# A change to a kernel

A Trainium2 kernel in raw Bass. Each change is traced through the code before it is run; then its result is given, and at the end why.

## The inputs

From the reference program:

~~~python
kernel_name = 'mk_conv_seq_d2_conv_nhwc512_r2_5fb94e'
~~~

The reference program's inputs, by name, type and shape:

~~~text
x: float32 [4, 32, 32, 256]
L0_conv_ln_g: float32 [256]
L0_conv_ln_b: float32 [256]
L0_conv_wq: float32 [256, 256]
L0_conv_bq: float32 [256]
L0_conv_wv: float32 [256, 256]
L0_conv_bv: float32 [256]
L0_conv_dw_w: float32 [256, 1, 7, 7]
L0_conv_dw_b: float32 [256]
L0_conv_pw_w: float32 [2, 256, 1, 1]
L0_conv_mq_w: float32 [256, 256]
L0_conv_mq_b: float32 [256]
L0_conv_mk_w: float32 [256, 256]
L0_conv_mk_b: float32 [256]
L0_conv_mv_w: float32 [256, 256]
L0_conv_mv_b: float32 [256]
L0_conv_mo_w: float32 [256, 256]
L0_conv_mo_b: float32 [256]
L0_conv_mlp_w: float32 [256, 256]
L0_conv_mlp_b: float32 [256]
L1_conv_w_theta: float32 [256, 32]
L1_conv_b_theta: float32 [32]
L1_conv_w_phi: float32 [256, 32]
L1_conv_b_phi: float32 [32]
L1_conv_w_g: float32 [256, 128]
L1_conv_b_g: float32 [128]
L1_conv_w_o: float32 [128, 256]
L1_conv_b_o: float32 [256]
L1_conv_sigma: float32 []
~~~

## The kernel

This version passes the check below. Parts that the changes do not touch are left out, as marked.

~~~python
from contextlib import ExitStack
import numpy as np
import concourse.bass as bass
from concourse import mybir
F32 = mybir.dt.float32
F32R = mybir.dt.float32r
I32 = mybir.dt.int32
ALU = mybir.AluOpType
ACT = mybir.ActivationFunctionType
AX = mybir.AxisListType
P = 128
B, H, W, C = 4, 32, 32, 256
HW = H * W
NT = HW // P
CB = C // P
R, KS = 2, 7
HG_, WG_ = H // R, W // R
S_ = HG_ * WG_
NH = 8
HD = C // NH
HQ = P // HD
NHG = NH // HQ
NJ = HW // C
C8, C2 = C // 8, C // 2
# ... lines 25 to 42 left out
    for st in range(2):
# ... lines 44 to 48 left out
    def __init__(self, sem, per, unit=1):
        self.sem, self.per, self.unit = sem, per, unit
    def at(self, b, n):
        assert 1 <= n <= self.per
        return (b * self.per + n) * self.unit
class Use:
    def __init__(self, tile, filled, drained, earlier):
        self.tile, self.filled, self.drained = tile, filled, drained
        self.empty, self.full, self.done = earlier, earlier + 1, earlier + 1
class Ring:
    def __init__(self, tiles, filled, drained, order):
        self.order = order
# ... lines 61 to 64 left out
    def use(self, *key):
        return self.uses[key]
# ... lines 67 to 71 left out
    at = UNITS * b + s - back
# ... lines 73 to 78 left out
def in_front(b, s, stage):
    slots_of = FRONT_SLOTS_OF_1 if b == 0 else FRONT_SLOTS
    return b + 1 < B and slots_of.get(stage) == s
def dense_order():
    order = [("qimg", 0, cb, jp) for cb in range(CB) for jp in range(2)]
# ... lines 84 to 86 left out
    for b, s in slots():
        n, m, mm = b + 1, b - 1, b - 2
        cur, post, fin = b < B, 0 <= m < B, 0 <= mm < B
        if unit_of(b, s, 1):
            order += [("mxt", *unit_of(b, s, 1))]
        if b == 0 and s == 0:
            order += [("vh", b)]
# ... lines 94 to 102 stand in the diff
            order += [("vh", b)] * cur
        if s == 3:
            order += ([("z", m, 1, jp) for jp in range(2)] + [("tp", m, 0)]) * post
# ... lines 106 to 135 left out
    m, mm = B - 1, B - 2
# ... lines 137 to 145 left out
    order = []
    for b, s in slots():
        for half in range(2):
# ... lines 149 to 154 left out
    order = []
# ... lines 156 to 163 left out
def build(nc, a, out):
    x_rows = a["x"].rearrange("b h w c -> b (h w) c")
# ... lines 166 to 168 left out
    with ctx:
# ... lines 170 to 188 left out
        mob_all = sb("mob_all", [P, C])
# ... lines 190 to 196 left out
        bth_c, bph_c, bg_c = cols[:, 0, 18:19], cols[:, 0, 19:20], cols[:, 0, 20:21]
# ... lines 198 to 206 left out
        corners = sb("corners", [P, 2, 2, 2 * C])
# ... lines 208 to 210 left out
        samp = sb("samp", [P, CB, C])
        pos = sb("pos", [P, 4])
        base = sb("base", [P, 4])
        rows = sb("rows", [P, 2])
# ... lines 215 to 217 left out
        corner_w = sb("corner_w", [P, 2, 2, 2])
        q_parts = sb("q_parts", [P, 2, NHG, HALF], F32R)
        k_parts = cstack[:, 0].rearrange("p k r x -> p (k r x)")[:, 0:2 * NHG * S_].rearrange(
# ... lines 221 to 224 left out
        k_st = sb("k_st", [P, 2, HQ, NHG, S_], F32R)
        q_st = sb("q_st", [P, NH, HW], F32R)
        vh = sb("vh", [P, 2, C])
# ... lines 228 to 238 left out
        zt = sb("zt", [P, CB, HW])
        th_st = sb("th_st", [P, HW], F32R)
        ph_st = sb("ph_st", [P, S_], F32R)
        ph_pool = mx_t[2 * C8:3 * C8, 0, :].bitcast(F32)
        g_pool = sb("g_pool", [P, S_])
# ... lines 244 to 269 left out
        dense = ring_of("dense", ps_d, dense_order())
# ... lines 271 to 273 left out
        def signal(name, per, unit=1):
            return Signal(sem(name), per, unit)
# ... lines 276 to 279 left out
        minus_rows = sem("minus_rows")
        P_EPS, P_ROWS, P_TAPS, P_QPAD, P_QPAD1, P_ONES, P_CONV, P_BV = 1, 2, 3, 4, 5, 6, 11, 13
# ... lines 282 to 288 stand in the diff
        ln1_aggr = signal("ln1_aggr", NT)
        ln1_log = signal("ln1_log", 1)
        ln1_dev = signal("ln1_dev", 1)
        ln1_scaled = signal("ln1_scaled", NT)
# ... lines 293 to 295 left out
        pos_step = signal("pos_step", 5)
        row_done = signal("row_done", 2)
        ramp_step = signal("ramp_step", 6)
        corners_in = [signal(f"corners_in{st}", 2, 16) for st in range(2)]
# ... lines 300 to 308 stand in the diff
        rden_done = signal("rden_done", UNITS)
        ln2_stat = signal("ln2_stat", NT)
        ln2_aggr = signal("ln2_aggr", NT)
        ln2_log = signal("ln2_log", 2)
        ln2_dev = signal("ln2_dev", 2)
# ... lines 314 to 320 stand in the diff
        max1_in = signal("max1_in", 2, 16)
        rd1_step = signal("rd1_step", 2)
        out_stored = signal("out_stored", 2, 16)
# ... lines 324 to 346 left out
        for at, name in ((0, "bq"), (2, "bv"), (4, "mq_b"), (6, "mk_b"), (8, "ln_g"), (10, "ln_b"), (12, "dw_b")):
            for_conv.add(vec_rows[at:at + 2, 0, :], a["L0_conv_" + name].rearrange("(t p) -> t p", p=P))
        for_conv.add(vec_rows[14:18, 0, :], a["L0_conv_pw_w"].rearrange("o (t p) h w -> (o t) (h w p)", p=P))
        for row in range(3):
# ... lines 351 to 366 left out
        for row in range(3):
# ... lines 368 to 377 left out
        def q_parts_tile(b, half):
            return z[0].rearrange("p k j c -> p (k j c)").rearrange(
                "p (a g s) -> p a g s", a=2, g=NHG).bitcast(F32R) if b == 0 and half else q_parts[:]
# ... lines 381 to 388 left out
        def over_rows(row, n):
            return row[:].rearrange("p (a c) -> p a c", a=1).broadcast_to([P, n, C])
        def by_rows_of(ps):
            return ps.rearrange("p a s -> p (a s)").rearrange("p (q j) -> p j q", j=NJ)
# ... lines 393 to 397 left out
        def _(sp):
            def load_a(b):
                if b:
                    sp.wait_ge(xln_ready.sem, xln_ready.at(b - 1, NT))
                rows = x_rows[b].rearrange("(t p) c -> p t c", p=P)
                for half in range(2):
                    sp.dma_start(xa[:, half * NJ:(half + 1) * NJ], rows[:, half * NJ:(half + 1) * NJ]
                                 ).then_inc(xa_in[half].sem, 16)
            def load_z(b):
                if b >= 2:
                    sp.wait_ge(out_stored.sem, out_stored.at(b - 2, 2))
                elif b == 1:
                    for hg in range(NHG):
# ... lines 411 to 418 stand in the diff
                    sp.wait_ge(k.drained, k.done)
                if b == 0:
                    stack_planes(sp, b, cb, (0, 1))
                    return
                if b:
# ... lines 424 to 452 stand in the diff
                    for jp in range(2):
                        k = dense.use("o", b, cb, jp)
                        sp.wait_ge(k.drained, k.done)
                    sp.dma_start(rows[:, cb], z[b % 2][:, cb]).then_inc(out_stored.sem, 16)
            def slot(b, s):
                n, mm = b + 1, b - 2
                cur, front, fin = b < B, n < B, 0 <= mm < B
                if in_front(b, s, "qimg1"):
                    stack_conv(n, 0)
# ... lines 462 to 472 stand in the diff
                    stack_conv(n, 1)
                if s == 5 and front:
                    stack_q(n, 0)
                if in_front(b, s, "kh"):
# ... lines 477 to 480 left out
            sp.wait_ge(setup_pool, P_ROWS)
            for_conv.start(sp)
            for_rest.start(sp)
            stack_conv(0, 0)
            stack_conv(0, 1)
            load_a(1)
# ... lines 487 to 492 stand in the diff
                slot(b, s)
            store(B - 2)
            store(B - 1)
            sp.wait_ge(out_stored.sem, out_stored.at(B - 1, 2))
        @block.tensor
        def _(pe):
# ... lines 499 to 543 left out
            def read_by(ring, *key):
                k = ring.use(*key)
                pe.wait_ge(k.drained, k.done)
# ... lines 547 to 570 left out
            def offsets(b):
                ps = open_bank(dense, "off", b)
                pe.wait_ge(conv_done.sem, conv_done.at(b, 1))
                read_by(dense, "conv", b, 1)
                for st in range(2):
                    for kt in range(CB):
                        ins = pe.matmul(ps[:, 0, 2 * st:2 * st + 2], gel[:, kt, st * P:(st + 1) * P], pw_c[:, kt:4:2],
                                        start=kt == 0, stop=kt == 1)
                close_bank(ins, dense, "off", b)
# ... lines 580 to 586 left out
            def keys(b):
                ps = open_bank(dense, "kh", b)
                pe.wait_ge(samp_step.sem, samp_step.at(b, 8))
# ... lines 590 to 594 left out
            def value_rows(b):
                ps = open_bank(dense, "vh", b)
                for rb in range(2):
                    for st in range(2):
                        ins = pe.matmul(ps[:, rb, :], samp[:, st, rb * P:(rb + 1) * P], w_vh[:, st, :],
                                        start=st == 0, stop=st == 1)
# ... lines 601 to 610 stand in the diff
                                    k_st[0:96, b % 2, h, hg, :], start=True, stop=True)
# ... lines 612 to 618 left out
            def shifted(b, u, pr):
                hg, c0 = unit_at(u)
                if pr == 0:
                    pe.wait_ge(max_in[u % 2].sem, max_in[u % 2].at(b, 2 * (u // 2) + 2))
# ... lines 623 to 629 left out
            def values(b, u):
                hg, _ = unit_at(u)
# ... lines 632 to 655 left out
            def turn_rows(b, cb):
                for kt in range(CB):
                    ps = open_bank(dense, "znt", b, cb, kt)
                    if kt == 0:
                        pe.wait_ge(zn_done.sem, zn_done.at(b, (cb + 1) * NJ))
                    for j in range(NJ):
                        ins = pe.transpose(ps[:, j // 2, (j % 2) * P:(j % 2 + 1) * P],
                                           norm_tile(b, cb)[:, j, kt * P:(kt + 1) * P], ident)
                    close_bank(ins, dense, "znt", b, cb, kt)
# ... lines 665 to 686 left out
            def project1(b, name, w, lh):
                ps = open_bank(dense, name, b, lh)
                for kt in range(CB):
                    read_by(dense, "yt", b, lh, kt)
                    ins = pe.matmul(ps[:].rearrange("p a s -> p (a s)"), w[:, kt, :],
                                    turned_tile(b)[:, kt, lh * HALF:(lh + 1) * HALF], start=kt == 0, stop=kt == 1)
                close_bank(ins, dense, name, b, lh)
# ... lines 694 to 700 stand in the diff
                                    ph_st[0:96, :], start=True, stop=True)
# ... lines 702 to 723 left out
            def sums1(b):
# ... lines 725 to 727 left out
                for mt in range(2):
                    for q in range(4):
                        rows = turned_tile(b)[:, mt].rearrange("p (cb j q r) -> p q cb j r", cb=2, q=4, j=NJ)[:, q]
# ... lines 731 to 744 left out
            def slot(b, s):
                n, m, mm = b + 1, b - 1, b - 2
# ... lines 747 to 762 stand in the diff
                    mix1(mm, 1)
                if s == 0 and cur:
                    scores(b, s, 0)
                if s == 0 and b == 0:
# ... lines 767 to 774 stand in the diff
                    value_rows(b)
# ... lines 776 to 888 left out
        def drain(ins, ring, *key):
            ins.then_inc(ring.use(*key).drained, 1)
        @block.scalar
        def _(act):
# ... lines 893 to 907 left out
            def residual_deviation(b, cb):
                with_exp()
                rows = slice(cb * NJ, (cb + 1) * NJ)
# ... lines 911 to 913 left out
                act.activation(rs2[:, rows], rs2[:, rows], ACT.Exp, scale=-0.5).then_inc(ln2_dev.sem, 1)
            def conv_gelu(b, cb):
                with_gelu()
                if cb == 0:
                    k = dense.use("conv", b, cb)
                    act.wait_ge(k.drained, k.done)
                    act.activation(gel[:, cb, :], gel[:, cb, :], ACT.Gelu).then_inc(conv_done.sem, 1)
                else:
                    ps = await_bank(act, dense, "conv", b, cb)
                    drain(act.activation(gel[:, cb, :], ps[:, 0, :], ACT.Gelu, bias=dwb_c[:, cb:cb + 1]),
                          dense, "conv", b, cb)
            def offset_tanh(b):
                with_gelu()
                ps = await_bank(act, dense, "off", b)
# ... lines 928 to 939 stand in the diff
            def key_hi(b):
                ps = await_bank(act, dense, "kh", b)
                for hg in range(NHG):
                    ins = act.activation(k_parts[:, 0, hg, :], ps[:, hg, :], ACT.Identity, bias=bkh_c[:, hg:hg + 1])
                ins.then_inc(k_hi_done.sem, 1)
            def max_out(b, u):
                ps = await_bank(act, dense, "mxt", b, u)
                n = UNITS * b + u
                if n >= 2:
                    act.wait_ge(max_in[n % 2].sem, 32 * (n // 2))
# ... lines 950 to 966 left out
            def norm_turned(b, cb):
                for kt in range(CB):
                    ps = await_bank(act, dense, "znt", b, cb, kt)
                    drain(act.activation(turned_tile(b)[:, kt, cb * HALF:(cb + 1) * HALF], ps[:].rearrange("p a s -> p (a s)"),
                                         ACT.Identity, bias=lnb_c[:, kt:kt + 1], scale=lng_c[:, kt:kt + 1]),
                          dense, "znt", b, cb, kt)
            def mlp_gelu(b, cb):
                with_gelu()
                for jp in range(2):
                    ps = await_bank(act, dense, "mlp", b, cb, jp)
                    drain(act.activation(norm_tile(b, cb)[:, 2 * jp:2 * jp + 2, :], ps[:], ACT.Gelu), dense, "mlp", b, cb, jp)
            def output_turned(b, cb):
                for kt in range(CB):
                    ps = await_bank(act, dense, "yt", b, cb, kt)
                    drain(act.activation(
                        turned_tile(b)[:, kt, cb * HALF:(cb + 1) * HALF].rearrange("p (q j) -> p q j", j=NJ),
                        ps[:].rearrange("p a (c q) -> p q (a c)", c=2), ACT.Copy), dense, "yt", b, cb, kt)
            def theta_hi(b, lh):
# ... lines 985 to 990 stand in the diff
                    act.wait_ge(max1_in.sem, max1_in.at(b - 1, 2))
                act.activation(mx1_t[:, 0, :], ps[0:4, 0, :], ACT.Copy).then_inc(max1_hi.sem, 1)
            def exps1(b, lh):
                with_exp()
                await_bank(act, t_ring, "t1", b, lh)
                drain(act.activation(turned_tile(b)[:, :, lh * HALF:(lh + 1) * HALF],
                                     ps_t[:].rearrange("p (m a) s -> p m (a s)", m=2), ACT.Exp), t_ring, "t1", b, lh)
            def slot(b, s):
                n, m = b + 1, b - 1
                cur, front, post = b < B, n < B, 0 <= m < B
# ... lines 1001 to 1014 left out
                if s == 4 and post:
# ... lines 1016 to 1021 stand in the diff
                    row_deviation(n + 1)
# ... lines 1023 to 1035 left out
                    mlp_gelu(m, 1)
                if s == 5 and post:
# ... lines 1038 to 1043 stand in the diff
                if s == 7 and cur:
                    residual_deviation(b, 0)
            def tail(m):
# ... lines 1047 to 1058 left out
                theta_hi(m, 0)
                norm_turned(m, 1)
# ... lines 1061 to 1066 stand in the diff
            def setup_copy(dst, src):
                act.activation(dst, src, ACT.Copy).then_inc(setup_act, 1)
# ... lines 1069 to 1110 left out
        def _(dve):
# ... lines 1112 to 1135 left out
            def bias_row_parts():
                dve.wait_ge(bias_rows_done, 2)
                lo = 32
# ... lines 1139 to 1143 left out
            def row_stats(b, tiles=range(NT)):
                for t in tiles:
                    if t % NJ == 0:
                        dve.wait_ge(xa_in[t // NJ].sem, xa_in[t // NJ].at(b, 1))
                    dve.bn_stats(st1[:, t, :], xa[:, t, :]).then_inc(ln1_stat.sem, 1)
                if NT - 1 not in tiles:
                    return
                dve.wait_ge(ln1_stat.sem, ln1_stat.at(b, NT))
                for t in range(NT):
                    dve.bn_aggr(mv1[:, t, :], st1[:, t, :]).then_inc(ln1_aggr.sem, 1)
            def row_scale(b, tiles):
                if 0 in tiles:
                    dve.wait_ge(ln1_aggr.sem, ln1_aggr.at(b, NT))
                for t in tiles:
                    dve.scalar_tensor_tensor(xa[:, t, :], xa[:, t, :], mv1[:, t, 0:1], lng_all[:], ALU.subtract,
                                             ALU.mult).then_inc(ln1_scaled.sem, 1)
            def row_shift(b, tiles):
                dve.wait_ge(ln1_dev.sem, ln1_dev.at(b, 1))
                if b >= 2 and 0 in tiles:
                    for hg in range(NHG):
                        await_bank(dve, dense, "qh", 0 if b == 2 else b - 1, 1, hg)
                for t in tiles:
                    dve.wait_ge(ln1_scaled.sem, ln1_scaled.at(b, t + 1))
                    dve.scalar_tensor_tensor(xln_tile(b)[:, t, :], xa[:, t, :], rs1[:, t:t + 1], lnb_all[:],
                                             ALU.mult, ALU.add).then_inc(xln_ready.sem, 1)
# ... lines 1169 to 1185 left out
            def query_lo(b, half):
                for hg in range(NHG):
                    ps = await_bank(dve, dense, "qh", b, half, hg)
                    dve.wait_ge(q_hi_done.sem, q_hi_done.at(b, 2 * half + hg + 1))
                    parts = q_parts_tile(b, half)
# ... lines 1191 to 1193 left out
            def conv_out(b, cb):
                ps = await_bank(dve, dense, "conv", b, cb)
                drain(dve.tensor_scalar(gel[:, cb, :], ps[:, 0, :], dwb_c[:, cb:cb + 1], None, ALU.add),
                      dense, "conv", b, cb)
# ... lines 1198 to 1230 left out
            def sampled(b):
                for st in range(2):
                    dve.wait_ge(corners_in[st].sem, corners_in[st].at(b, 2))
                    if st == 0:
                        dve.wait_ge(ramp_step.sem, ramp_step.at(b, 6))
                    for n in range(4):
                        below, right = divmod(n, 2)
                        corner = corners[:, st, below, right * C:(right + 1) * C]
                        weight = corner_w[:, below, right, st:st + 1]
                        if n == 0:
                            ins = dve.tensor_scalar(samp[:, st, :], corner, weight, None, ALU.mult)
                        else:
                            dve.wait_ge(samp_step.sem, samp_step.at(b, 4 * st + n))
                            ins = dve.scalar_tensor_tensor(samp[:, st, :], corner, weight, samp[:, st, :], ALU.mult,
                                                           ALU.add)
                        ins.then_inc(samp_step.sem, 1)
# ... lines 1247 to 1255 left out
                drain(dve.tensor_tensor(vh[:], ps[:], over_rows(bvh_all, 2), ALU.add), dense, "vh", b)
            def maxima(b, u, half):
                await_bank(dve, s_ring, "s", b, u, half)
                if half == 0 and UNITS * b + u >= 2:
                    await_bank(dve, dense, "mxt", *divmod(UNITS * b + u - 2, UNITS))
                drain(dve.tensor_reduce(mx[:, u % 2, half, :], ps_s[:], AX.X, ALU.max), s_ring, "s", b, u, half)
            def maxima_lo(b, u):
                ps = await_bank(dve, dense, "mxt", b, u)
                dve.wait_ge(max_hi.sem, max_hi.at(b, u + 1))
                drain(dve.tensor_tensor(mx_t[32:32 + HQ, u % 2, :], ps[0:HQ, 0, :], mx_t[0:HQ, u % 2, :].bitcast(F32),
                                        ALU.subtract), dense, "mxt", b, u)
            def normalise(b, u):
                hg, c0 = unit_at(u)
                dve.wait_ge(rden_done.sem, rden_done.at(b, u + 1))
                if b == 0 and u == 0:
# ... lines 1271 to 1278 stand in the diff
                    drain(dve.tensor_tensor(part, ps[:], part, ALU.add), dense, "z", b, cb, jp)
                    k = dense.use("z", b, cb, jp)
                    dve.wait_ge(k.drained, k.done)
# ... lines 1282 to 1284 left out
                first, last = cb * NJ, (cb + 1) * NJ
                dve.wait_ge(ln2_stat.sem, ln2_stat.at(b, last))
                for n in range(first, last):
                    dve.bn_aggr(mv2[:, n, :], st2[:, n - first, :]).then_inc(ln2_aggr.sem, 1)
            def residual_norm(b, cb):
                dve.wait_ge(ln2_dev.sem, ln2_dev.at(b, cb + 1))
                if cb:
                    dve.wait_ge(y_done.sem, y_done.at(b, 2))
                elif b:
                    dve.wait_ge(y_done.sem, y_done.at(b - 1, 4))
                for j in range(NJ):
                    n = cb * NJ + j
                    dve.tensor_scalar(norm_tile(b, cb)[:, j, :], z[b % 2][:, cb, j, :], mv2[:, n, 0:1], rs2[:, n:n + 1],
                                      ALU.subtract, ALU.mult).then_inc(zn_done.sem, 1)
            def outputs(b, cb):
                for jp in range(2):
                    k = dense.use("mlp", b, cb, jp)
                    part = z[b % 2][:, cb, 2 * jp:2 * jp + 2, :]
                    dve.wait_ge(k.drained, k.done)
                    dve.tensor_tensor(part, part, norm_tile(b, cb)[:, 2 * jp:2 * jp + 2, :], ALU.add).then_inc(y_done.sem, 1)
            def pooled(src, dst):
                return dve.tensor_reduce(
                    dst.rearrange("p (y x) -> p y x", x=W // 2),
                    src.rearrange("p a s -> p (a s)").rearrange("p (y i x k) -> p y x i k", i=2, k=2, x=W // 2),
# ... lines 1309 to 1340 stand in the diff
            def maxima1_lo(b):
                ps = await_bank(dve, dense, "mxt1", b)
                dve.wait_ge(max1_hi.sem, max1_hi.at(b, 1))
                drain(dve.tensor_tensor(mx1_t[:, 1, :], ps[0:4, 0, :], mx1_t[:, 0, :].bitcast(F32), ALU.subtract),
                      dense, "mxt1", b)
            def g_projected(b):
                ps = await_bank(dve, dense, "gwo", b)
                drain(dve.tensor_tensor(gwo[:], ps[:], over_rows(bo_all, 2), ALU.add), dense, "gwo", b)
            def result_rows(b, cb):
                for jp in range(2):
                    ps = await_bank(dve, dense, "o", b, cb, jp)
                    for jj in range(2):
                        j = 2 * jp + jj
                        n = cb * NJ + j
                        part = z[b % 2][:, cb, j, :]
                        ins = dve.scalar_tensor_tensor(part, ps[:, jj, :], rd1[:, n:n + 1], part, ALU.mult, ALU.add)
                    drain(ins, dense, "o", b, cb, jp)
            def result(b):
                ps = await_bank(dve, dense, "den", b)
                drain(dve.transpose(rden1, ps[:, 0, :]), dense, "den", b)
                k = dense.use("den", b)
                dve.wait_ge(k.drained, k.done)
                dve.reciprocal(rd1[:], rden1[:, 0:S_:32]).then_inc(rd1_step.sem, 1)
                dve.wait_ge(rd1_step.sem, rd1_step.at(b, 1))
                dve.tensor_scalar(rd1[:], rd1[:], sigma[:], None, ALU.mult).then_inc(rd1_step.sem, 1)
                dve.wait_ge(rd1_step.sem, rd1_step.at(b, 2))
                result_rows(b, 0)
            def slot(b, s):
                n, m, mm = b + 1, b - 1, b - 2
                cur, front, post, fin = b < B, n < B, 0 <= m < B, 0 <= mm < B
                if unit_of(b, s, 1):
                    maxima_lo(*unit_of(b, s, 1))
                if in_front(b, s, "qh1"):
# ... lines 1374 to 1379 stand in the diff
                    positions(n)
                if unit_of(b, s, 3):
                    normalise(*unit_of(b, s, 3))
                if s == 0 and fin:
                    result(mm)
# ... lines 1385 to 1414 stand in the diff
                if s == 3 and post:
                    residual_norm(m, 1)
                if in_front(b, s, "off"):
# ... lines 1418 to 1434 stand in the diff
                    if b == 0:
# ... lines 1436 to 1442 stand in the diff
                normalise(m, UNITS - 3)
                result(m - 1)
# ... lines 1445 to 1449 left out
                residual_norm(m, 1)
                theta_phi(m, 0)
# ... lines 1452 to 1461 stand in the diff
                result(m)
                result_rows(m, 1)
            row_stats(0)
# ... lines 1465 to 1490 left out
            for b, s in slots():
                slot(b, s)
# ... lines 1493 to 1504 stand in the diff
                    if part == 0:
                        pool.wait_ge(max_hi.sem, max_hi.at(b, u + 1))
                    else:
                        k = dense.use("mxt", b, u)
                        pool.wait_ge(k.drained, k.done)
                    pool.dma_start(q_st[96 + part:97 + part, hg * HQ:(hg + 1) * HQ, c0:c0 + S_].bitcast(F32),
                                   mx_t[32 * part:32 * part + HQ, u % 2, :].bitcast(F32)).then_inc(max_in[u % 2].sem, 16)
            def outputs(b, cb):
                for jp in range(2):
                    k = dense.use("mlp", b, cb, jp)
# ... lines 1515 to 1539 stand in the diff
                        pool.wait_ge(max1_hi.sem, max1_hi.at(b, 1))
                    else:
                        k = dense.use("mxt1", b)
                        pool.wait_ge(k.drained, k.done)
                    pool.dma_start(th_st[96 + part:97 + part, :].bitcast(F32),
                                   mx1_t[:, part, :].bitcast(F32)).then_inc(max1_in.sem, 16)
            def gather(b):
                if b:
                    pool.wait_ge(samp_step.sem, samp_step.at(b - 1, 8))
                for st in range(2):
                    for below in range(2):
                        if st == 0:
                            pool.wait_ge(row_done.sem, row_done.at(b, below + 1))
# ... lines 1553 to 1555 left out
                        ).then_inc(corners_in[st].sem, 16)
            def slot(b, s):
# ... lines 1558 to 1560 left out
                if in_front(b, s, "off"):
# ... lines 1562 to 1575 stand in the diff
            pool.memset(qpad[:], 0.0).then_inc(setup_pool, 1)
# ... lines 1577 to 1579 left out
            for px in range(2):
                for py in range(2):
                    pool.wait_ge(setup_pool, P_ONES + 2 * px + py)
                    rows = slice(32 * (2 * px + py), 32 * (2 * px + py) + 32)
                    pool.tensor_copy(taps_by_plane[rows, :, 1 - py:, 1 - px:],
                                     taps[rows, :, 1 - py::2, 1 - px::2]).then_inc(setup_pool, 1)
            pool.wait_ge(xln_ready.sem, xln_ready.at(0, NT))
# ... lines 1587 to 1624 left out
~~~

## The check

Each version is built for the chip and then run in the instruction-level simulator with its race detector on. The run must end, and the outputs must be finite and agree with the reference within bounds. A version can fail by a data race, a semaphore race, a deadlock, NaN or inf, wrong values, a read of memory that it has not written, or a refusal by the build. The simulator fills memory that was never written with NaN and refuses most reads of bytes that still belong to an earlier tile.

## Change 1, to the kernel above

~~~diff
--- before.py
+++ after.py
@@ -94,9 +94,9 @@
         if in_front(b, s, "off"):
             order += [("off", n)]
         if s == 0:
+            order += [("znt", m, 0, kt) for kt in range(CB)] * post
             order += [("den", mm)] * fin + [("o", mm, cb, jp) for cb in range(2) for jp in range(2)] * fin
             order += [("qimg", n, 0, jp) for jp in range(2)] * in_front(b, s, "qimg0")
-            order += [("znt", m, 0, kt) for kt in range(CB)] * post
         if s == 1:
             order += [("mlp", m, 0, jp) for jp in range(2)] * post
         if s == 2 and b:
@@ -282,7 +282,7 @@
         D_ORDERS, D_COLS, D_BIAS, D_ALL = 2, 3, 5, 6
         A_WQT, A_MQP, A_WVT, A_MKP, A_QUERY, A_KEY, A_ALL = 1, 2, 3, 4, 5, 6, 7
         xa_in = [signal(f"xa_in{half}", 1, 16) for half in range(2)]
-        z_in = signal("z_in", 1, 16)
+        z_in = [signal(f"z_in{half}", 1, 16) for half in range(2)]
         z_biased = signal("z_biased", 4)
         bias_rows_done = sem("bias_rows_done")
         ln1_stat = signal("ln1_stat", NT)
@@ -300,9 +300,9 @@
         samp_step = signal("samp_step", 8)
         weighted = signal("weighted", 6)
         k_hi_done = signal("k_hi_done", 1)
-        k_in = signal("k_in", 3, 16)
+        k_in = [signal(f"k_in{hg}", 3, 16) for hg in range(NHG)]
         q_hi_done = signal("q_hi_done", 2 * NHG)
-        q_in = [signal(f"q_in{half}", 3 * NHG, 16) for half in range(2)]
+        q_in = [[signal(f"q_in{half}_{hg}", 3, 16) for hg in range(NHG)] for half in range(2)]
         max_hi = signal("max_hi", UNITS)
         max_in = [signal(f"max_in{k}", UNITS, 16) for k in range(2)]
         den_log = signal("den_log", UNITS)
@@ -314,7 +314,7 @@
         zn_done = signal("zn_done", NT)
         y_done = signal("y_done", 4)
         th_hi = signal("th_hi", 2)
-        th_lo = signal("th_lo", 2)
+        ph_pooled = signal("ph_pooled", 2)
         ph_step = signal("ph_step", 4)
         g_bias = signal("g_bias", 1)
         max1_hi = signal("max1_hi", 1)
@@ -411,8 +411,15 @@
                         k = dense.use("qh", 1, 1, hg)
                         sp.wait_ge(k.filled, k.full)
                 else:
-                    sp.wait_ge(q_in[1].sem, q_in[1].at(0, 3 * NHG))
-                sp.dma_start(z[b % 2], x_rows[b].rearrange("(k p j) c -> p k j c", k=2, j=NJ)).then_inc(z_in.sem, 16)
+                    for hg in range(NHG):
+                        sp.wait_ge(q_in[1][hg].sem, q_in[1][hg].at(0, 3))
+                for half in range(2):
+                    load_z_half(b, half)
+            def load_z_half(b, half):
+                rows = x_rows[b].rearrange("(k p j) c -> p k j c", k=2, j=NJ)
+                sp.dma_start(z[b % 2][:, half], rows[:, half]).then_inc(z_in[half].sem, 16)
+            def behind_max_row(b, u):
+                sp.wait_ge(max_in[u % 2].sem, max_in[u % 2].at(b, 2 * (u // 2) + 2))
             def stack_conv(b, cb):
                 for jp in range(2):
                     k = dense.use("qimg", b, cb, jp)
@@ -424,29 +431,31 @@
                     k = dense.use("conv", b - 1, cb)
                     sp.wait_ge(k.filled, k.full)
                     if cb == 0:
-                        sp.wait_ge(k_in.sem, k_in.at(b - 1, 3))
+                        for hg in range(NHG):
+                            sp.wait_ge(k_in[hg].sem, k_in[hg].at(b - 1, 3))
                 stack_planes(sp, b, cb, range(4))
-            def stack_q(b, half):
-                for hg in range(NHG):
+            def stack_q(b, half, groups=range(NHG)):
+                for hg in groups:
                     k = dense.use("qh", b, half, hg)
                     sp.wait_ge(k.drained, k.done)
                 if b:
                     k = t_ring.use("t", b - 1, 4 * half + 3, 1)
                     sp.wait_ge(k.filled, k.full)
-                for hg in range(NHG):
+                for hg in groups:
                     for row, part in enumerate((0, 1, 0)):
                         sp.dma_start(
                             q_st[32 * row:32 * row + 32, hg * HQ:(hg + 1) * HQ, half * HALF:(half + 1) * HALF].bitcast(F32),
-                            q_parts_tile(b, half)[:, part, hg, :].bitcast(F32)).then_inc(q_in[half].sem, 16)
+                            q_parts_tile(b, half)[:, part, hg, :].bitcast(F32)).then_inc(q_in[half][hg].sem, 16)
             def stack_k(b):
                 k = dense.use("kh", b)
-                for row, part in enumerate((0, 0, 1)):
-                    if part == 0:
-                        sp.wait_ge(k_hi_done.sem, k_hi_done.at(b, 1))
-                    else:
-                        sp.wait_ge(k.drained, k.done)
-                    sp.dma_start(k_st[32 * row:32 * row + 32, b % 2].rearrange("p h g s -> p h (g s)").bitcast(F32),
-                                 k_parts[:, part].rearrange("p g s -> p (g s)").bitcast(F32)).then_inc(k_in.sem, 16)
+                for hg in range(NHG):
+                    for row, part in enumerate((0, 0, 1)):
+                        if part == 0:
+                            sp.wait_ge(k_hi_done.sem, k_hi_done.at(b, 1))
+                        else:
+                            sp.wait_ge(k.drained, k.done)
+                        sp.dma_start(k_st[32 * row:32 * row + 32, b % 2, :, hg, :].bitcast(F32),
+                                     k_parts[:, part, hg, :].bitcast(F32)).then_inc(k_in[hg].sem, 16)
             def store(b):
                 rows = out_rows[b].rearrange("(k p j) c -> p k j c", k=2, j=NJ)
                 for cb in range(2):
@@ -462,11 +471,20 @@
                 if s == 0 and fin:
                     store(mm)
                 if s == 1 and cur and b:
-                    stack_q(b, 1)
-                if s == 1 and n + 1 < B and b == 0:
-                    load_a(n + 1)
-                if s == 2 and cur:
+                    stack_q(b, 1, range(1) if b == B - 1 else range(NHG))
+                if s == 2 and cur and b < B - 1:
                     load_z(b)
+                if b == B - 1:
+                    if s == 2:
+                        behind_max_row(b, 1)
+                        stack_q(b, 1, range(1, NHG))
+                    if s == 3:
+                        behind_max_row(b, 2)
+                        sp.wait_ge(out_stored.sem, out_stored.at(b - 2, 2))
+                        load_z_half(b, 0)
+                    if s == 4:
+                        behind_max_row(b, 3)
+                        load_z_half(b, 1)
                 if s == 2 and 1 <= b and n + 1 < B:
                     load_a(n + 1)
                 if in_front(b, s, "conv0") and b:
@@ -487,6 +505,7 @@
             stack_q(0, 0)
             stack_k(0)
             stack_conv(1, 0)
+            load_a(2)
             stack_conv(1, 1)
             stack_q(0, 1)
             for b, s in slots():
@@ -601,10 +620,10 @@
                 close_bank(ins, dense, "vh", b)
             def scores(b, u, half):
                 hg, c0 = unit_at(u)
-                if u == 0 and half == 0:
-                    pe.wait_ge(k_in.sem, k_in.at(b, 3))
-                if u % 4 == 0 and half == 0:
-                    pe.wait_ge(q_in[u // 4].sem, q_in[u // 4].at(b, 3 * NHG))
+                if u in (0, 2) and half == 0:
+                    pe.wait_ge(k_in[hg].sem, k_in[hg].at(b, 3))
+                if u % 2 == 0 and half == 0:
+                    pe.wait_ge(q_in[u // 4][hg].sem, q_in[u // 4][hg].at(b, 3))
                 open_bank(s_ring, "s", b, u, half)
                 for h in range(HQ):
                     ins = pe.matmul(ps_s[:, h, :], q_st[0:96, hg * HQ + h, c0 + half * P:c0 + (half + 1) * P],
@@ -694,7 +713,8 @@
             def scores1(b, lh):
                 if lh == 0:
                     pe.wait_ge(ph_step.sem, ph_step.at(b, 4))
-                    pe.wait_ge(th_lo.sem, th_lo.at(b, 2))
+                    for half in range(2):
+                        read_by(dense, "tp", b, half)
                 open_bank(s_ring, "s1", b, lh)
                 for n in range(4):
                     ins = pe.matmul(ps_s[:, n, :], th_st[0:96, n * S_ + lh * P:n * S_ + (lh + 1) * P],
@@ -747,16 +767,20 @@
                 cur, post, fin = b < B, 0 <= m < B, 0 <= mm < B
                 if unit_of(b, s, 1):
                     max_rows(*unit_of(b, s, 1))
+                if in_front(b, s, "off") and b:
+                    offsets(n)
                 if in_front(b, s, "qh1"):
                     queries(n, 1)
                 if s and cur:
                     scores(b, s, 0)
                 if unit_of(b, s, 2):
                     shifted(*unit_of(b, s, 2), 0)
+                if in_front(b, s, "off") and b == 0:
+                    offsets(n)
                 if unit_of(b, s, 3):
                     values(*unit_of(b, s, 3))
-                if in_front(b, s, "off"):
-                    offsets(n)
+                if s == 0 and post:
+                    turn_rows(m, 0)
                 if s == 0 and fin:
                     sums1(mm)
                     mix1(mm, 0)
@@ -767,8 +791,6 @@
                     value_rows(b)
                 if in_front(b, s, "qimg0"):
                     q_image(n, 0)
-                if s == 0 and post:
-                    turn_rows(m, 0)
                 if s == 1 and post:
                     mlp_rows(m, 0)
                 if s == 2 and cur and b:
@@ -928,12 +950,15 @@
                 drain(act.activation(pos[:], ps[:, 0, 0:4], ACT.Tanh), dense, "off", b)
             def query_hi(b, half):
                 if half and b:
-                    act.wait_ge(q_in[0].sem, q_in[0].at(b, 3 * NHG))
+                    last = [(q_in[0][hg], b) for hg in range(NHG)]
                 elif b == 1:
-                    act.wait_ge(q_in[0].sem, q_in[0].at(0, 3 * NHG))
-                elif b:
-                    act.wait_ge(q_in[1].sem, q_in[1].at(b - 1, 3 * NHG))
+                    last = [(q_in[0][hg], 0) for hg in range(NHG)]
+                else:
+                    last = [(q_in[1][hg], b - 1) for hg in range(NHG)] if b else []
                 for hg in range(NHG):
+                    if last:
+                        parts, of = last[hg]
+                        act.wait_ge(parts.sem, parts.at(of, 3))
                     ps = await_bank(act, dense, "qh", b, half, hg)
                     act.activation(q_parts_tile(b, half)[:, 0, hg, :], ps[:].rearrange("p a s -> p (a s)"),
                                    ACT.Identity, bias=bqh_c[:, hg:hg + 1]).then_inc(q_hi_done.sem, 1)
@@ -985,6 +1010,16 @@
                 ps = await_bank(act, dense, "tp", b, lh)
                 act.activation(th_st[0:3 * C8, lh * HALF:(lh + 1) * HALF].rearrange("p (j q) -> p j q", j=NJ),
                                by_rows_of(ps[0:3 * C8]), ACT.Identity, bias=bth_c[0:3 * C8]).then_inc(th_hi.sem, 1)
+            def phi_hi(b):
+                act.wait_ge(ph_pooled.sem, ph_pooled.at(b, 2))
+                for row in range(3):
+                    act.activation(ph_st[row * C8:(row + 1) * C8], ph_pool, ACT.Identity,
+                                   bias=bph_c[2 * C8:3 * C8]).then_inc(ph_step.sem, 1)
+            def g_biased(b):
+                for lh in range(2):
+                    k = dense.use("g", b, lh)
+                    act.wait_ge(k.drained, k.done)
+                act.activation(g_pool[:], g_pool[:], ACT.Identity, bias=bg_c).then_inc(g_bias.sem, 1)
             def max_out1(b):
                 ps = await_bank(act, dense, "mxt1", b)
                 if b:
@@ -1016,6 +1051,7 @@
                     norm_turned(m, 1)
                 if s == 6 and post:
                     theta_hi(m, 1)
+                    phi_hi(m)
                 if s == 7 and post:
                     max_out1(m)
                 if s == 5 and n + 1 < B:
@@ -1038,6 +1074,8 @@
                     output_turned(m, 1)
                 if in_front(b, s, "kh"):
                     key_hi(n)
+                if s == 6 and post:
+                    g_biased(m)
                 if s == 7 and post:
                     exps1(m, 0)
                     exps1(m, 1)
@@ -1061,6 +1099,8 @@
                 mlp_gelu(m, 1)
                 output_turned(m, 1)
                 theta_hi(m, 1)
+                phi_hi(m)
+                g_biased(m)
                 max_out1(m)
                 exps1(m, 0)
                 exps1(m, 1)
@@ -1271,8 +1311,7 @@
                     dve.wait_ge(conv_in[1].sem, conv_in[1].at(1, 4))
                 drain(dve.tensor_tensor(att[:, hg, c0:c0 + S_], ps_v[:, 0, :], rden[:], ALU.mult), v_ring, "v", b, u)
             def residual(b, cb):
-                if cb == 0:
-                    dve.wait_ge(z_biased.sem, z_biased.at(b, 4))
+                dve.wait_ge(z_biased.sem, z_biased.at(b, 2 * cb + 2))
                 for jp in range(2):
                     ps = await_bank(dve, dense, "z", b, cb, jp)
                     part = z[b % 2][:, cb, 2 * jp:2 * jp + 2, :]
@@ -1309,32 +1348,21 @@
                     AX.XY, ALU.max)
             def theta_phi(b, lh):
                 ps = await_bank(dve, dense, "tp", b, lh)
+                pooled(ps[3 * C8:4 * C8], ph_pool[:, lh * P:(lh + 1) * P]).then_inc(ph_pooled.sem, 1)
                 dve.wait_ge(th_hi.sem, th_hi.at(b, lh + 1))
                 mid_rows, n = slice(C8, 2 * C8), slice(lh * HALF, (lh + 1) * HALF)
                 part = th_st[mid_rows, n].rearrange("p (j q) -> p j q", j=NJ)
-                dve.scalar_tensor_tensor(part, by_rows_of(ps[mid_rows]), bth_c[mid_rows], part.bitcast(F32), ALU.add,
-                                         ALU.subtract).then_inc(th_lo.sem, 1)
-                drain(pooled(ps[3 * C8:4 * C8], ph_pool[:, lh * P:(lh + 1) * P]), dense, "tp", b, lh)
+                drain(dve.scalar_tensor_tensor(part, by_rows_of(ps[mid_rows]), bth_c[mid_rows], part.bitcast(F32),
+                                               ALU.add, ALU.subtract), dense, "tp", b, lh)
             def g_rows(b, lh):
                 ps = await_bank(dve, dense, "g", b, lh)
                 drain(pooled(ps[:], g_pool[:, lh * P:(lh + 1) * P]), dense, "g", b, lh)
-            def phi_parts(b):
-                for lh in range(2):
-                    k = dense.use("tp", b, lh)
-                    dve.wait_ge(k.drained, k.done)
-                bias = bph_c[2 * C8:3 * C8]
-                for row in range(3):
-                    dve.tensor_scalar(ph_st[row * C8:(row + 1) * C8], ph_pool, bias, None,
-                                      ALU.add).then_inc(ph_step.sem, 1)
+            def phi_lo(b):
+                dve.wait_ge(ph_pooled.sem, ph_pooled.at(b, 2))
                 dve.wait_ge(ph_step.sem, ph_step.at(b, 3))
                 lo = ph_st[2 * C8:3 * C8]
-                dve.scalar_tensor_tensor(lo, ph_pool, bias, lo.bitcast(F32), ALU.add,
+                dve.scalar_tensor_tensor(lo, ph_pool, bph_c[2 * C8:3 * C8], lo.bitcast(F32), ALU.add,
                                          ALU.subtract).then_inc(ph_step.sem, 1)
-            def g_biased(b):
-                for lh in range(2):
-                    k = dense.use("g", b, lh)
-                    dve.wait_ge(k.drained, k.done)
-                dve.tensor_scalar(g_pool[:], g_pool[:], bg_c, None, ALU.add).then_inc(g_bias.sem, 1)
             def maxima1(b, lh):
                 await_bank(dve, s_ring, "s1", b, lh)
                 drain(dve.tensor_reduce(mx1[:, lh, :], ps_s[:], AX.X, ALU.max), s_ring, "s1", b, lh)
@@ -1374,6 +1402,10 @@
                     query_lo(n, 1)
                 if s and cur:
                     maxima(b, s, 0)
+                if s == 0 and post:
+                    residual_norm(m, 0)
+                if s == 2 and b == 0:
+                    row_stats(n + 1)
                 if s == 2 and in_front(b, 1, "qimg1"):
                     q_image(n, 1)
                 if in_front(b, s, "off"):
@@ -1385,30 +1417,31 @@
                     result_rows(mm, 1)
                 if s == 0 and cur:
                     maxima(b, s, 0)
-                if s == 0 and post:
-                    residual_norm(m, 0)
                 if in_front(b, s, "qimg0"):
-                    row_shift(n, range(NJ, NT))
                     q_image(n, 0)
                 if s == (2 if b else 0) and cur:
                     value_rows(b)
-                if in_front(b, s, "conv0"):
+                if in_front(b, s, "conv0") and b:
                     conv_out(n, 0)
                 if s == 3 and post:
                     residual(m, 1)
-                    theta_phi(m, 0)
                 if s == 6 and post:
                     theta_phi(m, 1)
-                    phi_parts(m)
+                    phi_lo(m)
                 if s == 7 and post:
                     maxima1_lo(m)
                 if s == 7 and post:
                     g_projected(m)
                 if cur:
                     maxima(b, s, 1)
+                if in_front(b, s, "conv0") and b == 0:
+                    conv_out(n, 0)
+                if s == 2 and b == 0:
+                    row_scale(n + 1, range(NT))
                 if s == 6 and post:
                     maxima1(m, 0)
                 if s == 3 and post:
+                    theta_phi(m, 0)
                     g_rows(m, 0)
                 if in_front(b, s, "qh0"):
                     query_lo(n, 0)
@@ -1418,17 +1451,11 @@
                     corner_weights(n)
                 if s == 4 and b and n + 1 < B:
                     row_stats(n + 1)
-                if s in (3, 4) and b == 0:
-                    row_stats(n + 1, range(NJ) if s == 3 else range(NJ, NT))
-                if s == 5 and n + 1 < B:
-                    row_scale(n + 1, range(NT) if b else range(NJ))
+                    row_scale(n + 1, range(NT))
                 if s == 6 and post:
                     g_rows(m, 1)
-                    g_biased(m)
                 if in_front(b, s, "kh"):
                     key_lo(n)
-                if s == 6 and b == 0:
-                    row_scale(n + 1, range(NJ, NT))
                 if s == 6 and post:
                     maxima1(m, 1)
                 if s == 7 and cur:
@@ -1436,7 +1463,7 @@
                         for_rest.wait(dve)
                     residual(b, 0)
                 if s == 7 and n + 1 < B:
-                    row_shift(n + 1, range(NJ))
+                    row_shift(n + 1, range(NT))
             def tail(m):
                 maxima_lo(m, UNITS - 1)
                 residual_norm(m, 0)
@@ -1452,10 +1479,9 @@
                 g_rows(m, 0)
                 outputs(m, 1)
                 theta_phi(m, 1)
-                phi_parts(m)
+                phi_lo(m)
                 maxima1(m, 0)
                 g_rows(m, 1)
-                g_biased(m)
                 maxima1(m, 1)
                 maxima1_lo(m)
                 g_projected(m)
@@ -1493,12 +1519,11 @@
             tail(B - 1)
         @block.gpsimd
         def _(pool):
-            def bias_rows(b):
-                pool.wait_ge(z_in.sem, z_in.at(b, 1))
-                for half in range(2):
-                    for jp in range(2):
-                        part = z[b % 2][:, half, 2 * jp:2 * jp + 2, :]
-                        pool.tensor_tensor(part, part, over_rows(mob_all, 2), ALU.add).then_inc(z_biased.sem, 1)
+            def bias_rows(b, half):
+                pool.wait_ge(z_in[half].sem, z_in[half].at(b, 1))
+                for jp in range(2):
+                    part = z[b % 2][:, half, 2 * jp:2 * jp + 2, :]
+                    pool.tensor_tensor(part, part, over_rows(mob_all, 2), ALU.add).then_inc(z_biased.sem, 1)
             def max_row(b, u):
                 hg, c0 = unit_at(u)
                 for part in range(2):
@@ -1515,25 +1540,24 @@
                     part = z[b % 2][:, cb, 2 * jp:2 * jp + 2, :]
                     pool.wait_ge(k.drained, k.done)
                     pool.tensor_tensor(part, part, norm_tile(b, cb)[:, 2 * jp:2 * jp + 2, :], ALU.add).then_inc(y_done.sem, 1)
-            def sampled(b):
-                pool.wait_ge(ramp_step.sem, ramp_step.at(b, 6))
-                for st in range(2):
-                    pool.wait_ge(corners_in[st].sem, corners_in[st].at(b, 2))
-                    if st == 0:
-                        k = dense.use("vh", b - 1)
-                        pool.wait_ge(k.filled, k.full)
-                    for n in range(4):
-                        below, right = divmod(n, 2)
-                        corner = corners[:, st, below, right * C:(right + 1) * C]
-                        weight = corner_w[:, below, right, st:st + 1]
-                        pool.tensor_scalar(corner if n else samp[:, st, :], corner, weight, None, ALU.mult
-                                           ).then_inc(weighted.sem if n else samp_step.sem, 1)
-                    for n in range(1, 4):
-                        below, right = divmod(n, 2)
-                        pool.wait_ge(weighted.sem, weighted.at(b - 1, 3 * st + n))
-                        pool.wait_ge(samp_step.sem, samp_step.at(b, 4 * st + n))
-                        pool.tensor_tensor(samp[:, st, :], samp[:, st, :], corners[:, st, below, right * C:(right + 1) * C],
-                                           ALU.add).then_inc(samp_step.sem, 1)
+            def sampled(b, st):
+                pool.wait_ge(corners_in[st].sem, corners_in[st].at(b, 2))
+                if st == 0:
+                    pool.wait_ge(ramp_step.sem, ramp_step.at(b, 6))
+                    k = dense.use("vh", b - 1)
+                    pool.wait_ge(k.filled, k.full)
+                for n in range(4):
+                    below, right = divmod(n, 2)
+                    corner = corners[:, st, below, right * C:(right + 1) * C]
+                    weight = corner_w[:, below, right, st:st + 1]
+                    pool.tensor_scalar(corner if n else samp[:, st, :], corner, weight, None, ALU.mult
+                                       ).then_inc(weighted.sem if n else samp_step.sem, 1)
+                for n in range(1, 4):
+                    below, right = divmod(n, 2)
+                    pool.wait_ge(weighted.sem, weighted.at(b - 1, 3 * st + n))
+                    pool.wait_ge(samp_step.sem, samp_step.at(b, 4 * st + n))
+                    pool.tensor_tensor(samp[:, st, :], samp[:, st, :], corners[:, st, below, right * C:(right + 1) * C],
+                                       ALU.add).then_inc(samp_step.sem, 1)
             def max_row1(b):
                 for part in range(2):
                     if part == 0:
@@ -1562,14 +1586,17 @@
                     gather(n)
                 if s == 1 and 0 <= m < B:
                     outputs(m, 0)
+                if s == (4 if 0 < b < B - 1 else 5 if b else 6):
+                    bias_rows(b, 0)
                 if s == 4 and 0 <= m < B:
                     outputs(m, 1)
-                if s == 5 and n < B:
-                    sampled(n)
+                if s in ((5,) if b else (4, 5)) and n < B:
+                    for st in range(2) if b else (s - 4,):
+                        sampled(n, st)
                 if s == 7 and 0 <= m < B:
                     max_row1(m)
-                if s == 6 and b < B:
-                    bias_rows(b)
+                if s == (6 if b else 7):
+                    bias_rows(b, 1)
             pool.memset(eps[:], EPS).then_inc(setup_pool, 1)
             pool.memset(vec_rows[:], 0.0).then_inc(setup_pool, 1)
             pool.memset(taps_by_plane, 0.0).then_inc(setup_pool, 1)
~~~

### Trace

1. The hunks in order.
- dense_order: `znt m,0` moves ahead of `den`/`o` in slot 0.
- `z_in` splits per half; `k_in` per hg (per 3); `q_in` per half and hg (per 3); `th_lo` becomes `ph_pooled`.
- SP: `load_z` in two halves, `behind_max_row`, `stack_q` by groups, `stack_k` as six DMAs, image 3 spread over slots 1 to 4, `load_a(2)` moves to the prologue.
- PE: waits in `scores` and `scores1`; `offsets` earlier; `turn_rows(m, 0)` ahead of `sums1`.
- ACT: `query_hi` waits per hg; new `phi_hi`, `g_biased`.
- DVE: `residual` wait, `theta_phi` reordered, `phi_lo`, slot moves.
- Pool: `bias_rows` per half, `sampled` per st.

2. Constants: B=4, NT=8, NJ=4, NHG=2, HQ=4, S_=256, HALF=512. `u // 4` and `4 * half + 3` give 8 units. `unit_at` is left out; the new waits fit hg = (u//2)%2.

3. `k_in`, `q_in`. Each `k_in[hg]` gets three DMAs, 48 per image; `at(b, 3)` is the full count (48, 96, 192 for b=0, 1, 3). `scores` waits on hg 0 at u=0 and hg 1 at u=2; units 4 and 6 follow on PE. `q_in[h][hg]` likewise at u=0, 2, 4, 6. The next image's fill sits behind `stack_conv`'s `k_in[hg].at(b - 1, 3)` and `t_ring ... filled`. Shapes in `stack_k`: destination 32×4×256, source 128×256, 32768 elements each. `query_hi` writes `[:, 0, hg, :]` after the DMAs of that same hg; `query_lo` follows through `q_hi_done`. For b=3, `stack_q(3, 1)` gives hg 0 in slot 1 and hg 1 in slot 2, both ahead of u=4 and u=6; `behind_max_row(3, 1)` asks `max_in[1]` for (3·8+2)·16 = 416, the same form as in `shifted`. Counts agree.

4. Ring order against PE. Ring: mxt, off, znt, den, o. If `off` and `qh1` share a slot, PE now opens off first for b>0; `FRONT_SLOTS` is left out, so this is not decided. `turn_rows(m, 0)` before `sums1` matches the new ring. It needs `zn_done.at(m, 4)`; DVE now issues `residual_norm(m, 0)` before `result(mm)`, so `result`'s wait for `den` can be met. The position of ACT's `norm_turned(m, 0)` is left out.

5. `load_a(2)` waits `xln_ready.at(1, 8)` = 16. The removed `row_shift(n, range(NJ, NT))` under `in_front(b, s, "qimg0")` could have supplied part of it for n=1. But `stack_conv(1, 0)` is printed in the passing prologue and waits on the drain of qimg(1, 0), so image 1's `row_shift` lies in the DVE prologue (left out). For n=2, 3: slot 7 now gives all eight. `xa` readers of image 1 end with `row_shift`, which that wait covers. `row_stats(2)` in slot (0,2), `row_scale` later in the same slot, ACT `row_deviation` in slot 5, `row_shift` in slot 7: no cycle seen.

6. `z` loads and bias. `load_z_half(3, 0)` waits `out_stored.at(1, 2)` = 64; half 1 follows on SP. Pool conditions: `bias_rows(b, 0)` in slot 6, 4, 4, 5 for b=0..3; `bias_rows(b, 1)` in slot 7, 6, 6, 6. The guard `b < B` is gone; at b=4 `z_in` would be asked for 80 and hang. PE, ACT and DVE have `tail` functions and SP stores B-2 and B-1 after the loop, which indicates slots end at b=3; `slots()` is left out. `z_biased` counts 2 then 4 per image in Pool order; `residual(b, 0)` waits 4b+2, `residual(b, 1)` 4b+4. For b=0 slot 7, `residual(0, 0)` needs only half 0. Consistent.

7. `phi_hi` on ACT. It waits `ph_pooled.at(b, 2)`, reads `ph_pool` (partitions 64..95), writes `ph_st` rows 0..95, three increments; `phi_lo` waits 4b+3, adds the fourth; `scores1` waits 4b+4. Earlier PE readers of `ph_st`, `scores1(b-1)` and `shifted1(b-1)`, precede project `tp(b, 1)` on PE, whose fill precedes the pooled op. `g_biased` waits both `g` drains, attached to the pooled writes. The old reader of `g_pool` is on PE, left out. `pooled` overwrites `ph_pool` of image b-1, last read by ACT `phi_hi` and DVE `phi_lo`; DVE waited `ph_step` 3 for ACT's reads, and `phi_lo`'s own increment comes back to DVE through `scores1`, which waits for it, and the `s1` fill that `maxima1` awaits. Closed. `ph_pool` aliases `mx_t[64:96, 0]`; `max_row` reads partitions 0..3 and 32..35 only.

8. `scores1`: the `tp` drain is now on the `scalar_tensor_tensor` that writes the low rows, so `read_by` for both halves covers DVE's write, and ACT's through `th_hi`. The bank is freed on that instruction while `pooled` is an earlier DVE read; the Trainium skill, "PSUM — Partial Sum Buffer", gives the VectorE queue as strict FIFO.

9. `theta_phi`: is the new first DVE read of bank `tp` ordered against ACT? Old code:
`ps = await_bank(dve, dense, "tp", b, lh)`; `dve.wait_ge(th_hi...)`; then both DVE reads.
New code: `await_bank`, then `pooled(ps[3 * C8:4 * C8], ...)`, then the `th_hi` wait. ACT: `await_bank(act, dense, "tp", b, lh)`, then reads `by_rows_of(ps[0:3 * C8])`. Both start on the same `filled` count, first for tp(0, 0), and nothing orders them. The tile is `[P, 2, 256]` fp32, 2 KiB, one bank. With C8=32, ACT reads partitions 0..95 (quadrants 0 to 2) and DVE reads 96..127 (quadrant 3). The same skill page states that two engines on one bank and quadrant collide, reads included, while different quadrants of one bank run clean. The partitions are disjoint and both accesses are reads; PE's write is behind `filled` for both. So this is unordered but not a conflict under the quadrant rule; a bank-wide rule would flag it.

10. `residual_norm(m, 0)` earlier: it waits `ln2_dev` and `y_done.at(m - 1, 4)`, given by Pool in slot 4 of the previous round. It writes `norm_tile` and reads `z[m % 2]`; `result(mm)` works on `z[mm % 2]`, the other buffer. `theta_phi(m, 0)` behind `maxima(b, 3, 1)`: PE needs DVE's drain of tp before reopening that bank; PE's slot 3 order is left out. `conv_out(1, 0)` moves later for b=0; its consumer waits on `drained`.

11. Pool `sampled(1, 0)` in slot (0,4): it needs `gather(1)` earlier on Pool and `ramp_step.at(1, 6)` from `corner_weights(1)`, both in the `off` slot for b=0, value left out. `vh(0)` is filled in slot 0. `weighted.at(0, 1..3)` then 4..6 and `samp_step` 9..15 keep their order. `row_shift(n+1, range(NT))` writes all tiles after the `qh` await under `0 in tiles`, one place for both halves.

12. Weighing. No printed line gives a certain fault. Possible ones, in order met: a cycle through ring order in left-out slots (steps 4, 10, 11), and the unordered ACT/DVE reads of bank `tp` in step 9. The riskiest new access is that `pooled` read; it is closed by the slices `ps[3 * C8:4 * C8]` against `ps[0:3 * C8]`, separate quadrants. The forecast is a pass, with a race the likeliest alternative.

Verdict before the run: it passes the check (chance of passing: 60 in 100).

### Result

The version failed with a data race.

~~~text
RaceCondition: Single-core race (core 0)
WRITE(zt) without proper synchronization with prior op READ(zt) which is PE instruction #1134, but this WRITE is only synchronized with PE instructions through #1129.
Prior Instruction I-1723 :  PE Matmult wait:S[shifted0_drained]>=30 out=[dt.float32@ps_d2_set:[[512, 32], [1, 256]]] in=[dt.float32@zt_set:[[2048, 128], [128, 8], [1, 32]], dt.float32@ones_set:[[32, 128], [1, 32]]] start_tensor_calc=True stop_tensor_calc=False tile_size=(128, 32) tile_position=(0, 0) 
Current Instruction I-3575 : ACT Activation wait:S[dense0_filled]>=27 out=[dt.float32@zt_set:[[2048, 128], [1, 512]]] in=[dt.float32@ps_d0_set:[[512, 128], [1, 512]], dt.float32@cols_set+10:[[96, 128], [1, 1]], dt.float32@cols_set+8:[[96, 128], [1, 1]], 0] func=ActivationFunctionType.Identity  update:S[dense0_drained]++1
~~~

## Trying a fix

The message sets ACT's write of `zt` at `dense0_filled` >= 27 against PE read #1134; that write is ordered only after PE #1129. Its operands, `cols` +10 and +8, likely `lnb_c` and `lng_c`, fit `norm_turned(1, 0)`. The read, with `ones` and output in `ps_d2`, fits `sums1(0)`, so the turned tile is likely shared by neighbouring images. Change 1 puts `turn_rows(m, 0)` ahead of `sums1(mm)`, so the `znt` fill no longer implies that image `mm`'s exponentials were read. The repair must put turning after `sums1` and both `mix1` calls, which likely read them too. An ACT wait for the last `o` fill could deadlock: three banks, likely, make `o` need a drained `znt`. Both the PE call and its ring entry therefore return to their old places.

~~~diff
--- before.py
+++ after.py
@@ -95,7 +95,7 @@
             order += [("off", n)]
         if s == 0:
-            order += [("znt", m, 0, kt) for kt in range(CB)] * post
             order += [("den", mm)] * fin + [("o", mm, cb, jp) for cb in range(2) for jp in range(2)] * fin
             order += [("qimg", n, 0, jp) for jp in range(2)] * in_front(b, s, "qimg0")
+            order += [("znt", m, 0, kt) for kt in range(CB)] * post
         if s == 1:
             order += [("mlp", m, 0, jp) for jp in range(2)] * post
@@ -780,6 +780,4 @@
                 if unit_of(b, s, 3):
                     values(*unit_of(b, s, 3))
-                if s == 0 and post:
-                    turn_rows(m, 0)
                 if s == 0 and fin:
                     sums1(mm)
@@ -792,4 +790,6 @@
                 if in_front(b, s, "qimg0"):
                     q_image(n, 0)
+                if s == 0 and post:
+                    turn_rows(m, 0)
                 if s == 1 and post:
                     mlp_rows(m, 0)
~~~

PE again issues `sums1(mm)` and both `mix1` calls before `turn_rows(m, 0)`, so the `znt` fill that `norm_turned` awaits comes after every read of the old tile. Ring and PE order agree as in the passing kernel, and the earlier `residual_norm(m, 0)` on DVE stays. No `signal` count changes. The remaining risk is a fault hidden behind this one in the other moves, such as the `tp` reads, the image 3 loads or the new `offsets` place. A pass is likelier than not. Chance of passing: 70 in 100.

The patched version passed the check.

The run confirms that turning behind `sums1(mm)` removes the race and that the remaining hunks pass together; it proves no hunk alone, and the patched version was not run on a chip. The patch cures but over-orders: turning again waits behind `scores`, `q_image` and `mix1(mm, 1)`, so the early turning is given up. "must" for "both `mix1` calls" guesses at left-out bodies. Directly behind `mix1(mm, 0)` could serve, with the ring reordered to match, if `mix1(mm, 1)` reads nothing of the half that `norm_turned(m, 0)` writes; its body is left out.

## Why change 1 failed

Of PE's own work, a bank's fill signal orders its consumer behind the signalling instruction and what PE issued ahead of it, and behind nothing later. The Trainium skill, "TensorE: Matmul & The Clock Gate", states that matmuls start and end in program order. In the passing kernel that order let the one wait in `norm_turned` vouch for the reads of `sums1(mm)` and for any reads of `zt` in `mix1`.

A chip would be exposed too: the Trainium skill, "Trainium Architecture — The Big Picture", says engines synchronize only through semaphores (not run on a chip).

The trace in hindsight. Step 4 visited the move and closed it on ring order and deadlock alone: "`turn_rows(m, 0)` before `sums1` matches the new ring." It never asked what the consumer of the "znt" bank writes. The printed `norm_turned` writes `turned_tile(b)[:, kt, cb * HALF:(cb + 1) * HALF]` behind one wait, and the printed `sums1` reads `turned_tile(b)[:, mt]` over both `cb` halves. With one tile `zt` of shape `[P, CB, HW]` as the likely backing, a write-after-read held only by PE order could be suspected from the printed lines. "The position of ACT's `norm_turned(m, 0)` is left out" was true but did not settle it.

Step 12 therefore left this race off its list of possible faults and ranked the wrong access as riskiest. The `pooled` read of step 9 stands unchanged in the patched version, which passes the check. The semaphore counts of steps 3, 5 and 6 recount correctly.

To carry over. When a PE stage moves earlier, list what the consumer of its filled signal overwrites in SBUF, and check that every PE read of the old contents of those bytes still stands ahead of the signalling instruction, or that another wait of the consumer covers it.
